# A change to a kernel

A Trainium2 kernel in raw Bass. Each change is traced through the code before it is run; then its result is given, and at the end why.

## The inputs

The reference program's inputs, by name, type and shape:

~~~text
L0_attn_x: float32 [2, 1024, 128]
L0_attn_Wg_w: float32 [128, 128]
L0_attn_Wg_b: float32 [128]
L0_attn_Wr_w: float32 [128, 128]
L0_attn_Wr_b: float32 [128]
L0_attn_Wk_w: float32 [128, 128]
L0_attn_Wk_b: float32 [128]
L0_attn_Wv_w: float32 [128, 128]
L0_attn_Wv_b: float32 [128]
L0_attn_Wo_w: float32 [128, 128]
L0_attn_Wo_b: float32 [128]
L0_attn_mg: float32 [128]
L0_attn_mr: float32 [128]
L0_attn_mk: float32 [128]
L0_attn_mv: float32 [128]
L0_attn_w: float32 [16, 8]
L0_attn_u: float32 [16, 8]
L0_ffn_Wqkv: float32 [6, 128, 3072]
L0_ffn_q_scale: float32 [6, 64]
L0_ffn_k_scale: float32 [6, 64]
L0_ffn_Wo: float32 [6, 1024, 128]
L0_ffn_ln_g: float32 [6, 128]
L0_ffn_ln_b: float32 [6, 128]
L0_ffn_W1: float32 [6, 128, 682]
L0_ffn_b1: float32 [6, 682]
L0_ffn_W2: float32 [6, 341, 128]
L0_ffn_b2: float32 [6, 128]
L0_c: float32 [2, 128]
L0_wmod: float32 [128, 768]
L1_attn_w_qkv: float32 [3072, 128]
L1_attn_w_out: float32 [128, 1024]
L1_attn_rel_bias: float32 [255, 16]
L1_ffn_gate_w: float32 [128, 8]
L1_ffn_w1: float32 [8, 128, 512]
L1_ffn_b1: float32 [8, 512]
L1_ffn_w2: float32 [8, 512, 128]
L1_ffn_b2: float32 [8, 128]
L1_c: float32 [2, 128]
L1_wmod: float32 [128, 768]
~~~

## The kernel

This version passes the check below. Parts that the changes do not touch are left out, as marked.

~~~python
from contextlib import ExitStack
import concourse.bass as bass
import concourse.mybir as mybir
F32 = mybir.dt.float32
BF16 = mybir.dt.bfloat16
F32R = mybir.dt.float32r
U32 = mybir.dt.uint32
ALU = mybir.AluOpType
ACT = mybir.ActivationFunctionType
AX = mybir.AxisListType
P = 128
B = 2
N = 1024
TOK = B * N
CH = 512
NCH = TOK // CH
PAD = 33
LAYERS = 6
HEADS = 16
HD = 64
PAIRS = HEADS // 2
WIN = 32
BLK = 128
WPB = BLK // WIN
SLOTS = TOK // BLK
INNER = HEADS * HD
FF = 341
FB = 3
# ... lines 29 to 34 left out
def build(nc, A, out):
    with ExitStack() as whole:
# ... lines 37 to 40 left out
        bank = whole.enter_context(nc.psum_tensor("bank", [P, 8, CH], F32))
        x_main = sb("x_main", [P, B, N])
        h_in = sb("h_in", [P, B, PAD + N])
        h_mid = sb("h_mid", [P, B, PAD + N])
        ident = sb("ident", [P, P])
        mean_w = sb("mean_w", [P, P])
        eps = sb("eps", [P, 1])
        mod = sb("mod", [P, 2, 6, B])
# ... lines 49 to 60 left out
                S = type("S", (), first_sems)
# ... lines 62 to 112 left out
def time_mixing_and_local(nc, A, sb, sem, bank, ident, mean_w, eps, x_main, h_in, h_mid, mod, gate_a):
    ALL = LAYERS * SLOTS
    PAIR = 2 * BLK
    CHUNKS = ALL // 2
    BLOCKS = SLOTS // 2
    WCH = 6
    WS = 10
    with ExitStack() as ctx:
# ... lines 121 to 132 left out
        mask = buf("mask", [P, 2, PAIRS * HD], BF16)
        ident_b = buf("ident_b", [P, P], BF16)
        center_w = buf("center_w", [P, P])
# ... lines 136 to 138 left out
        qk = buf("qk", [P, 2, 2 * INNER])
        ssq = buf("ssq", [P, 2, 2 * HEADS])
        rn = buf("rn", [P, 2, 2 * HEADS])
        least = buf("least", [P, 2])
# ... lines 143 to 145 left out
        k_t = buf("k_t", [P, 2, PAIRS, WIN + BLK])
# ... lines 147 to 156 left out
        f_gate = buf("f_gate", [P, FB, PAIR])
        f_rstd, f_hid = f_squares, f_gate
        mask_f = f_squares[:, 0:2 * HD].rearrange("p (a k) -> p a k", a=2)
# ... lines 160 to 169 left out
        S = type("S", (), sems)
# ... lines 171 to 176 left out
        STEPS = range(-4, ALL + 5)
# ... lines 178 to 182 left out
        T = type("T", (), t_sems)
        numbers = [s.num for s in (*sems.values(), *t_sems.values())]
        vec = buf("vec", [P, 14])
# ... lines 186 to 189 left out
        neg_b = vec[:, 13:14]
        def rows(t, n):
            return t.rearrange("p (a k) -> p a k", a=n)
        wmod = rows(v_tok[:, :, :, :].rearrange("p a b n -> p (a b n)")[:, 0:2 * 6 * P], 2)
        tm_w = rows(w_1[:, 1, 0:5 * P], 5)
        group_mean_w, g_center, g_mix = (w_2[:, 1, i, :] for i in range(3))
        stat = rows(prob[:, :, :, :, :].rearrange("p a h b k -> p (a h b k)"), NCH)
        mixed = v[:, :, :, :, :].rearrange("p r w h d -> p (r w h d)").rearrange("p (r i n) -> p r i n", r=2, i=4)
# ... lines 198 to 205 stand in the diff
        def live(g):
            return 0 <= g < ALL
        def even(i, back):
            c = (i - back) // 2
            return c if (i - back) % 2 == 0 and 0 <= c < CHUNKS else None
        def tokens(t, g):
            lo = PAD + g % SLOTS // 2 * BLK
# ... lines 213 to 290 left out
        with nc.Block(no_gpsimd_drain=True) as blk:
            @blk.sync
            def _(sp):
# ... lines 294 to 304 left out
                def load_scale(layer, i):
# ... lines 306 to 309 left out
                    if i == 0:
                        sp.dma_start(qk_scale[:, r, 0, :], src.to_broadcast([P, 2 * HD])).then_inc(s_scale[r], 16)
                    else:
                        a, h = (i - 1) // 2, (i - 1) % 2
                        to, at = HD * a + 32 * h, HD * a + 32 - 32 * h
                        sp.dma_start(qk_scale[:, r, 1, to:to + 32], src[:, at:at + 32].to_broadcast([P, 32]))\
                          .then_inc(s_scale[r], 16)
                def load_x(c):
                    if c >= BLOCKS:
                        sp.wait_ge(S.ff_out, c - BLOCKS + 1)
                    if c >= 2:
                        sp.wait_ge(S.staged, c - 1)
                    for f, back in halves:
# ... lines 323 to 328 stand in the diff
                        for par in range(2):
                            lo = HD * par
                            sp.dma_start(v[lo:lo + WIN, g % 2, 0, :, :], v[lo + WIN:lo + 2 * WIN, g % 2, WPB - 1, :, :])\
                              .then_inc(S.look, 16)
                    for par in range(2):
                        lo = HD * par
                        src = v_tok[:, g % 2, par, :].rearrange("p (h d) -> p h d", d=HD)
                        sp.dma_start(v[lo + WIN:lo + 2 * WIN, g % 2, 0, :, :], src[0:WIN]).then_inc(s_v[g % 2], 16)
# ... lines 337 to 364 left out
                sp.dma_start(group_mean_w, A["group_mean"]).then_inc(T.w, 16)
                load_w(0)
                load_w(1)
                sp.dma_start(mask_f, A["mask"]).then_inc(S.mask, 16)
# ... lines 369 to 373 left out
                    load_layer(0, n)
                for k in range(2, WCH):
                    load_w(k)
# ... lines 377 to 389 stand in the diff
                    if live(i + 1):
                        load_v(i + 1)
                    if even(i, 3) is not None:
                        load_f_x(even(i, 3))
# ... lines 394 to 416 left out
            def _(pool):
                def split_low(k):
                    pool.wait_ge(S.w_high, k + 1)
                    pool.tensor_tensor(w_low[:, k % WS, :], w_raw[:, k % 2, :], w_high[:, k % WS, :].bitcast(F32),
                                       ALU.subtract).then_inc(S.w_low, 1)
# ... lines 422 to 438 left out
                def rotate(g, a):
# ... lines 440 to 453 left out
                    pool.tensor_tensor(qr[:, g % 2, half], qr[:, g % 2, half], t_sin[:, :], ALU.add).then_inc(S.rotated, 1)
                def clear_look(g):
                    pool.wait_ge(S.scores, g - 1)
                    pool.memset(k_t[:, g % 2, :, 0:WIN], 0.0).then_inc(S.k_cleared, 1)
                def add_bias(n):
                    if n == 0:
                        pool.wait_ge(T.mod, 3)
                    pool.wait_ge(T.a_mean, n + 1)
                    pool.tensor_scalar(piece(x_main, n), piece(x_main, n), bias_gated[:, n % 2:n % 2 + 1], None, ALU.add)\
# ... lines 463 to 473 stand in the diff
                    add_bias(n)
# ... lines 475 to 496 stand in the diff
                        split_low(k)
                    if live(i + 1):
                        rotate(i + 1, 0)
                    c = even(i, -3)
# ... lines 501 to 514 left out
            def _(pe):
# ... lines 516 to 524 left out
                def project_qk(g, j):
                    if j == 0:
                        pe.wait_ge(S.staged, g // 2 + 1)
                    project(g, ("qk", g, j), WCH * (g // SLOTS) + j).then_inc(S.proj, 1)
                def project_v(g, par):
                    project(g, ("v", g, par), WCH * (g // SLOTS) + 4 + par).then_inc(S.v_proj, 1)
                def turn_qk(g, j):
                    if j % 2 == 0:
                        pe.wait_ge(S.rotated, 2 * g + j // 2 + 1)
                    wait_free(pe, "turn", g, j)
                    for n in range(4):
                        mm = pe.transpose(bank[:, turn_bank("turn", g, j), n * P:(n + 1) * P],
                                          qr[:, g % 2, (4 * j + n) * P:(4 * j + n + 1) * P], ident[:, :])
                    mm.then_inc(S.turned, 1)
# ... lines 539 to 546 stand in the diff
                        pe.wait_ge(S.av_out, 2 * (g - 2) + 1)
                    for par in range(2):
                        pe.matmul(bank[:, score_bank(g, par), :], ident_b[:, :], mask[:, 1 if has_look(g) else 0, :],
                                  start=True, stop=False, skip_group_check=True)
                    for hp in range(PAIRS):
# ... lines 552 to 630 left out
                def modulation(la):
                    pe.wait_ge(T.wmod, 16)
                    pe.wait_ge(T.silu, 1)
                    for j in range(6):
                        mm = pe.matmul(bank[:, 6 + la, j * B:(j + 1) * B], wmod[:, la, j * P:(j + 1) * P], c_silu[:, la, :],
                                       start=True, stop=True)
                    mm.then_inc(T.mod_mm, 1)
                def first_mean(n):
# ... lines 639 to 642 left out
                    pe.matmul(bank[:, n, :], center_w[:, :], piece(x_main, n), start=True, stop=True).then_inc(T.a_mean, 1)
                def first_var(n):
                    pe.wait_ge(T.a_squared, n + 1)
# ... lines 646 to 724 stand in the diff
                            turn_qk(i, j)
                        if live(i + 2):
                            project_qk(i + 2, j)
                    if even(i, 5) is not None:
                        variance(even(i, 5))
                    if live(i - 2):
# ... lines 731 to 753 left out
            def _(act):
                def split_high(k):
                    act.wait_ge(s_w[k % 2], 16 * (k // 2 + 1))
                    wait_place(act, k)
                    act.copy(w_high[:, k % WS, :], w_raw[:, k % 2, :]).then_inc(S.w_high, 1)
                def empty_qk(g, j):
# ... lines 760 to 763 left out
                    act.copy(qk[:, g % 2, j * CH:(j + 1) * CH], bank[:, turn_bank("qk", g, j), :]).then_inc(S.proj_out, 1)
                def square_qk(g):
                    act.wait_ge(S.proj_out, 4 * (g + 1))
                    if g >= 2:
                        act.wait_ge(S.turned, 4 * (g - 1))
                    act.activation(qr[:, g % 2, :], qk[:, g % 2, :], ACT.Square).then_inc(S.squared, 1)
# ... lines 770 to 776 stand in the diff
                    act.wait_ge(S.clamped, g + 1)
                    act.activation(rn[:, g % 2, :], rn[:, g % 2, :], ACT.Ln, bias=least[:, 1:2]).then_inc(S.ln, 1)
                    act.wait_ge(S.ln, g + 1)
                    act.activation(rn[:, g % 2, :], rn[:, g % 2, :], ACT.Exp, scale=-0.5).then_inc(S.inv_norm, 1)
                def empty_v(g, par):
# ... lines 782 to 784 left out
                    act.copy(v_tok[:, g % 2, par, :], bank[:, turn_bank("v", g, par), :]).then_inc(S.v_out, 1)
# ... lines 786 to 828 left out
                def gate(c):
                    layer = c // BLOCKS
                    for j in range(FB):
# ... lines 832 to 835 left out
                        act.activation(f_gate[0:m, j, :], bank[0:m, turn_bank("up", c, j), 0:PAIR], ACT.Gelu,
                                       bias=lvec[0:m, layer % 2, 6 + j:7 + j]).then_inc(S.gated, 1)
                    act.preload_act_table_set("natural_log_exp_and_others")
                def first_square(n):
                    act.wait_ge(T.a_mean, n + 1)
                    act.activation(stat[:, n, :], bank[:, n, :], ACT.Square).then_inc(T.a_squared, 1)
                def first_rstd(n):
                    act.wait_ge(T.a_var, n + 1)
# ... lines 844 to 887 stand in the diff
                act.preload_act_table_set("natural_log_exp_and_others")
                act.wait_ge(T.consts, 4)
# ... lines 890 to 892 left out
                    first_rstd(n)
                act.wait_ge(T.w, 48)
# ... lines 895 to 929 stand in the diff
                            empty_turned(i, j)
                        if live(i + 2):
                            empty_qk(i + 2, j)
                    if live(i - 2):
                        empty_att(i - 2, 0)
                        empty_att(i - 2, 1)
                    if even(i, 5) is not None:
                        inverse_dev(even(i, 5))
                    for k in splits_at(i):
                        if k % WCH < 4:
                            split_high(k)
                    if live(i + 1):
                        empty_v(i + 1, 0)
                    if live(i - 1):
                        empty_prob(i - 1, 0)
                        empty_prob(i - 1, 1)
                    if even(i, 5) is not None:
# ... lines 947 to 952 stand in the diff
                        exponent(i)
                    if even(i, 5) is not None:
# ... lines 955 to 960 stand in the diff
                        if k % WCH >= 4:
                            split_high(k)
            @blk.vector
            def _(dve):
# ... lines 965 to 1028 left out
                def hidden(c, j):
                    n, m = FB * c + j, FROWS[j]
                    dve.wait_ge(S.gated, n + 1)
                    dve.scalar_tensor_tensor(out=f_hid[0:m, j, :], in0=bank[0:m, turn_bank("up", c, j), PAIR:2 * PAIR],
                                             scalar=lvec[0:m, c // BLOCKS % 2, 3 + j:4 + j], in1=f_gate[0:m, j, :],
                                             op0=ALU.add, op1=ALU.mult).then_inc(S.hidden, 1)
                def finish(c):
                    dve.wait_ge(S.down, c + 1)
                    if c % BLOCKS < BLOCKS - 1:
                        dve.wait_ge(s_x[(c + 1) % 2], 32 * ((c + 1) // 2 + 1))
                    dve.scalar_tensor_tensor(out=block(h_in, c),
# ... lines 1040 to 1049 stand in the diff
                    dve.wait_ge(T.gate_steps, 3 * la + 1)
                    dve.tensor_scalar(a, a, -1.0, None, ALU.add).then_inc(T.gate_steps, 1)
                    dve.wait_ge(T.gate_steps, 3 * la + 2)
                    dve.tensor_tensor(g, g, a, ALU.mult).then_inc(T.gate_steps, 1)
                    dve.wait_ge(T.gate_steps, 3 * la + 3)
                    dve.scalar_tensor_tensor(out=g, in0=g, scalar=0.25, in1=a, op0=ALU.max, op1=ALU.mult).then_inc(T.mod, 1)
                def first_scale(n):
                    if n == 0:
                        dve.wait_ge(T.mod, 1)
# ... lines 1059 to 1064 stand in the diff
                        dve.wait_ge(T.proj_g, n - 1)
                        dve.wait_ge(T.mix, 3 * (n - 1))
                    dve.tensor_tensor(diff[:, n % 2, :], piece(h_mid, n, PAD), piece(h_mid, n, PAD, 1), ALU.subtract)\
                       .then_inc(T.diff, 1)
                    dve.wait_ge(T.diff, n + 1)
                def mix(n, i, used):
                    if n >= 2:
                        dve.wait_ge(used, n - 1)
                    share = 5 + (2, 3, 1)[i]
                    dve.scalar_tensor_tensor(out=mixed[:, n % 2, i, :], in0=diff[:, n % 2, :], scalar=vec[:, share:share + 1],
                                             in1=piece(h_mid, n, PAD, 1), op0=ALU.mult, op1=ALU.add).then_inc(T.mix, 1)
                def keys_values(n):
                    if n >= 2:
# ... lines 1078 to 1084 stand in the diff
                        dve.wait_ge(T.decay, 2)
                    else:
                        dve.wait_ge(T.scan, n)
                    dve.wait_ge(T.kv, n + 1)
                    dve.tensor_tensor_scan(acc[:, n, :], decay[:, 1:2].to_broadcast([P, CH]), kv[:, n % 2, :],
                                           0.0 if n < 2 else acc[:, n - 2, CH - 1:CH], ALU.mult, ALU.add).then_inc(T.scan, 1)
                def receive(n):
                    dve.wait_ge(T.scan, n + 1)
                    dve.scalar_tensor_tensor(out=kv[:, n % 2, :], in0=kv[:, n % 2, :], scalar=vec[:, 10:11], in1=acc[:, n, :],
# ... lines 1094 to 1160 stand in the diff
                        shift_scores(i, 0)
                    if even(i, 5) is not None:
                        norm(even(i, 5))
                    if even(i, 6) is not None:
                        finish(even(i, 6))
                    if live(i):
# ... lines 1167 to 1172 stand in the diff
                        for j in range(FB):
                            hidden(even(i, 5), j)
                    if live(i - 2):
                        add_residual(i - 2)
                    if live(i - 1):
# ... lines 1178 to 1180 left out
def full_attention(nc, A, sb, sem, bank, ident, h_in, padded, x_chunk, mod):
    QB = N // P
    PER = B * QB
    UNITS = PAIRS * PER
    HALVES = PAIRS * B
    UPQ = 4
# ... lines 1187 to 1192 left out
    with ExitStack() as ctx:
# ... lines 1194 to 1222 left out
        S = type("S", (), sems)
# ... lines 1224 to 1277 left out
        STEPS = range(UNITS + 2 * UPQ)
        with nc.Block(no_gpsimd_drain=True) as block:
# ... lines 1280 to 1327 left out
            def _(pool):
# ... lines 1329 to 1354 left out
                def add(n):
# ... lines 1356 to 1379 left out
            def _(pe):
# ... lines 1381 to 1426 left out
                def weigh_v(q, s):
# ... lines 1428 to 1432 left out
                    for kb in range(KB // UPQ * s, KB // UPQ * (s + 1)):
                        for a in range(4):
                            rows = slice(32 * a, 32 * a + 32)
# ... lines 1436 to 1442 left out
                def spread_inverse(q):
# ... lines 1444 to 1446 left out
                    for a in range(4):
                        rows = slice(32 * a, 32 * a + 32)
# ... lines 1449 to 1484 left out
            def _(act):
# ... lines 1486 to 1510 left out
                def exponent(u):
# ... lines 1512 to 1518 left out
                    act.activation(prob[:, u % 2, 0, :], bank[:, 0:2, :].rearrange("p a n -> p (a n)"), ACT.Exp,
                                   bias=neg_max[:, u % 2, 0:1], accum_out=sums[:, 0:1]).then_inc(S.probs, 1)
# ... lines 1521 to 1523 left out
                    for part in range(2):
                        act.activation(prob[:, u % 2, 1, CH * part:CH * part + CH], bank[:, 2 + part, :], ACT.Exp,
                                       bias=neg_max[:, u % 2, 1:2], accum_out=sums[:, 1 + part:2 + part]).then_inc(S.probs, 1)
# ... lines 1527 to 1629 left out
def experts(nc, A, sb, sem, bank, ident, h_in, x_main, mod, out):
    CHUNKS = EXPERTS * NCH
    with ExitStack() as ctx:
# ... lines 1633 to 1666 left out
        S = type("S", (), {n: sem(f"s_ex_{n}") for n in names})
# ... lines 1668 to 1676 left out
        with nc.Block(no_gpsimd_drain=True) as block:
            @block.sync
            def _(sp):
# ... lines 1680 to 1705 left out
                rows = out.rearrange("b (t p) d -> p (b t) d", p=P)
# ... lines 1707 to 1717 left out
                def split_low(e):
                    r = e % 2
                    pool.wait_ge(S.w_high, 2 * e + 1)
                    pool.tensor_tensor(w1_low[:, r, :], w1[:, r, :], w1_high[:, r, :].bitcast(F32), ALU.subtract)\
                        .then_inc(S.w_low, 1)
                    pool.wait_ge(S.w_high, 2 * e + 2)
                    pool.tensor_tensor(w2_low[:, r, :, :], w2[:, r, :, :], w2_high[:, r, :, :].bitcast(F32), ALU.subtract)\
                        .then_inc(S.w_low, 1)
# ... lines 1726 to 1794 left out
                def split_high(e):
                    r = e % 2
                    act.wait_ge(s_w1[r], 16 * (e // 2 + 1))
                    if e >= 2:
                        act.wait_ge(S.up, EFB * NCH * (e - 1))
                    act.copy(w1_high[:, r, :], w1[:, r, :]).then_inc(S.w_high, 1)
                    act.wait_ge(s_w2[r], 16 * (e // 2 + 1))
                    if e >= 2:
                        act.wait_ge(S.down, NCH * (e - 1))
                    act.copy(w2_high[:, r, :, :], w2[:, r, :, :]).then_inc(S.w_high, 1)
# ... lines 1805 to 1927 left out
    scale = np.power(base[None, :], power[:, None]).astype(f)
    qk = np.stack([scale * f(8.0), f(1.0) / scale], 1)
# ... lines 1930 to 1936 left out
    key = np.arange(HD)
# ... lines 1938 to 1940 left out
    mask = np.where(np.stack([start, allowed], 1), f(0), f(-1e30)).astype(f)
# ... lines 1942 to 2005 left out
~~~

## The check

Each version is built for the chip and then run in the instruction-level simulator with its race detector on. The run must end, and the outputs must be finite and agree with the reference within bounds. A version can fail by a data race, a semaphore race, a deadlock, NaN or inf, wrong values, a read of memory that it has not written, or a refusal by the build. The simulator fills memory that was never written with NaN and refuses most reads of bytes that still belong to an earlier tile.

## Change 1, to the kernel above

~~~diff
--- before.py
+++ after.py
@@ -198,8 +198,13 @@
         diff, key = (rows(q_t[:, i, :, :].rearrange("p h t -> p (h t)"), 2) for i in range(2))
         acc = rows(prob_t[:, :, :, :].rearrange("p r h t -> p (r h t)"), NCH)
         kv = rows(w_o[:, 1, :, :].rearrange("p h t -> p (h t)"), 2)
-        gates = rows(qk[:, 0, :], NCH)
-        g_stat = rows(qk[:, 1, :], NCH)
+        gates = mixed[:, :, 3, :]
+        g_stat = stat
+        b_stat = f_gate[:, 0:2, :].rearrange("p a t -> p (a t)")
+        KEY, VALUE = (0, 0, 0, 0), (1, 1, 1, 1)
+        RECEIVE, GATE = (2, 2, 0, 0), (3, 3, 1, 1)
+        GROUP_MEAN, GROUP_VAR = (4, 4, 2, 2), (5, 5, 7, 7)
+        OUTPUT, SECOND_VAR = (6, 6, 0, 0), (3, 3, 1, 1)
         def piece(t, n, lead=0, back=0):
             lo = lead + n // 2 * CH - back
             return t[:, n % 2, lo:lo + CH]
@@ -323,6 +328,9 @@
                         sp.dma_start(x_s[f, c % 2, :, :], block(h_in, c, back, f)).then_inc(s_x[c % 2], 16)
                 def load_v(g):
                     sp.wait_ge(S.v_out, 2 * (g + 1))
+                    if g == 0:
+                        sp.wait_ge(S.cleared, 5)
+                        sp.wait_ge(T.sum, NCH)
                     if g >= 2:
                         sp.wait_ge(S.av, g - 1)
                     if has_look(g):
@@ -377,13 +385,14 @@
                 sp.wait_ge(T.out, 2)
                 load_x(0)
                 load_x(1)
-                sp.wait_ge(T.out, NCH)
                 for i in STEPS:
                     for layer in range(1, LAYERS):
                         for j, at in enumerate((-13, -12, -9, -7, -5, -3)):
                             if i == SLOTS * layer + at:
                                 load_w(WCH * layer + j)
                     if even(i, -5) is not None and even(i, -5) >= 2:
+                        if even(i, -5) == BLOCKS // 2:
+                            sp.wait_ge(T.out, NCH)
                         load_x(even(i, -5))
                     if live(i + 2) and has_look(i + 2):
                         look_back(i + 2)
@@ -463,11 +472,16 @@
                         .then_inc(T.biased, 1)
                 def bound_exponent(n):
                     pool.wait_ge(T.e, n + 1)
-                    pool.tensor_scalar(gates[:, n, :], gates[:, n, :], 3e38, None, ALU.min).then_inc(T.e_min, 1)
+                    pool.tensor_scalar(gates[:, n % 2, :], gates[:, n % 2, :], 3e38, None, ALU.min).then_inc(T.e_min, 1)
                 pool.memset(mean_w[:, :], 1.0 / P).then_inc(T.consts, 1)
                 pool.memset(eps[:, :], LN_EPS).then_inc(T.consts, 1)
                 pool.memset(h_in[:, :, 0:PAD], 0.0).then_inc(T.consts, 1)
                 pool.memset(h_mid[:, :, 0:PAD - 1], 0.0).then_inc(T.consts, 1)
+                pool.memset(least[:, 0:1], -1e-24).then_inc(S.cleared, 1)
+                pool.wait_ge(S.cleared, 1)
+                pool.memset(least[:, 1:2], 1e-24).then_inc(S.cleared, 1)
+                pool.wait_ge(S.cleared, 2)
+                pool.memset(k_t[:, :, :, 0:WIN], 0.0).then_inc(S.cleared, 1)
                 split_low(0)
                 split_low(1)
                 for n in range(NCH):
@@ -475,22 +489,21 @@
                 pool.wait_ge(S.tables, 32)
                 scale_tables(0)
                 scale_tables(1)
-                for n in range(NCH):
-                    bound_exponent(n)
-                    split_low(2 + n)
+                bound_exponent(0)
+                split_low(2)
+                bound_exponent(1)
+                split_low(3)
+                split_low(4)
+                bound_exponent(2)
+                split_low(5)
                 stage(0)
+                bound_exponent(3)
                 stage(1)
                 pool.wait_ge(T.proj_g, NCH)
                 pool.memset(h_mid[:, :, PAD - 1:PAD], 0.0).then_inc(T.h_cleared, 1)
-                pool.wait_ge(T.out, NCH)
-                pool.memset(k_t[:, :, :, 0:WIN], 0.0).then_inc(S.cleared, 1)
                 for par in range(2):
-                    pool.wait_ge(S.cleared, par + 1)
+                    pool.wait_ge(S.cleared, par + 3)
                     pool.memset(v[HD * par:HD * par + WIN, :, 0, :, :], 0.0).then_inc(S.cleared, 1)
-                pool.wait_ge(S.cleared, 3)
-                pool.memset(least[:, 0:1], -1e-24).then_inc(S.cleared, 1)
-                pool.wait_ge(S.cleared, 4)
-                pool.memset(least[:, 1:2], 1e-24).then_inc(S.cleared, 1)
                 for i in STEPS:
                     late = [k for k in splits_at(i - 1) if k % WCH >= 4]
                     for k in late[0:1]:
@@ -539,8 +552,9 @@
                 def scores(g):
                     pe.wait_ge(S.turn_out, 4 * (g + 1))
                     if g == 0:
-                        pe.wait_ge(S.cleared, 3)
+                        pe.wait_ge(S.cleared, 5)
                         pe.wait_ge(S.cast, 3)
+                        pe.wait_ge(T.b_scaled, NCH)
                     if g >= 1:
                         pe.wait_ge(S.shifted, 2 * g)
                     if g >= 2:
@@ -646,79 +660,133 @@
                     if n >= 2:
                         pe.wait_ge(T.a_ln, n - 1)
                     pe.matmul(bank[:, 4 + n % 2, :], mean_w[:, :], stat[:, n, :], start=True, stop=True).then_inc(T.a_var, 1)
-                def mix_project(n, i, emptied, done):
+                def project_mixed(n, i, o, done):
+                    pe.wait_ge(T.mix, 3 * n + i + 1)
+                    pe.matmul(bank[:, o, :], tm_w[:, (2, 3, 1)[i], :], mixed[:, n % 2, i, :], start=True, stop=True)\
+                      .then_inc(done, 1)
+                def project_key(n):
                     if n == 0:
-                        pe.wait_ge(T.a_scaled, i + 1)
+                        pe.wait_ge(T.a_scaled, 1)
+                    elif n < 3:
+                        pe.wait_ge(T.key, n)
                     else:
-                        pe.wait_ge(emptied, n)
-                    pe.wait_ge(T.mix, 3 * n + i + 1)
-                    pe.matmul(bank[:, i, :], tm_w[:, (2, 3, 1)[i], :], mixed[:, n % 2, i, :], start=True, stop=True)\
-                      .then_inc(done, 1)
+                        pe.wait_ge(T.rw, 3)
+                    project_mixed(n, 0, KEY[n], T.proj_k)
+                def project_value(n):
+                    if n == 0:
+                        pe.wait_ge(T.a_scaled, 2)
+                    elif n < 3:
+                        pe.wait_ge(T.kv, n)
+                    else:
+                        pe.wait_ge(T.e, 3)
+                    project_mixed(n, 1, VALUE[n], T.proj_v)
+                def project_receptance(n):
+                    if n == 0:
+                        pe.wait_ge(T.a_scaled, 3)
+                    elif n == 1:
+                        pe.wait_ge(T.rw, 1)
+                    else:
+                        pe.wait_ge(T.key, n + 1)
+                    project_mixed(n, 2, RECEIVE[n], T.proj_r)
                 def project_gate(n):
                     if n == 0:
                         pe.wait_ge(T.a_scaled, 4)
                         pe.wait_ge(T.made, 2)
+                    elif n == 1:
+                        pe.wait_ge(T.e, 1)
                     else:
-                        pe.wait_ge(T.e, n)
-                    pe.matmul(bank[:, 3, :], tm_w[:, 0, :], piece(h_mid, n, PAD, 1), start=True, stop=False)
-                    pe.matmul(bank[:, 3, :], g_mix, diff[:, n % 2, :], start=False, stop=True).then_inc(T.proj_g, 1)
+                        pe.wait_ge(T.kv, n + 1)
+                    pe.matmul(bank[:, GATE[n], :], tm_w[:, 0, :], piece(h_mid, n, PAD, 1), start=True, stop=False)
+                    pe.matmul(bank[:, GATE[n], :], g_mix, diff[:, n % 2, :], start=False, stop=True).then_inc(T.proj_g, 1)
                 def group_mean(n):
                     if n == 0:
                         pe.wait_ge(T.a_ln, 3)
+                    elif n == 2:
+                        pe.wait_ge(T.rw, 2)
                     else:
                         pe.wait_ge(T.gated, n)
                     pe.wait_ge(T.rw, n + 1)
-                    pe.matmul(bank[:, 4, :], g_center, kv[:, n % 2, :], start=True, stop=True).then_inc(T.g_mean, 1)
+                    pe.matmul(bank[:, GROUP_MEAN[n], :], g_center, kv[:, n % 2, :], start=True, stop=True).then_inc(T.g_mean, 1)
                 def group_var(n):
                     if n == 0:
                         pe.wait_ge(T.a_ln, 4)
                         pe.wait_ge(T.w, 48)
+                    elif n == 2:
+                        pe.wait_ge(T.mod_out, 2)
                     else:
                         pe.wait_ge(T.g_ln, n)
                     pe.wait_ge(T.g_squared, n + 1)
-                    pe.matmul(bank[:, 5, :], group_mean_w, g_stat[:, n, :], start=True, stop=True).then_inc(T.g_var, 1)
+                    pe.matmul(bank[:, GROUP_VAR[n], :], group_mean_w, g_stat[:, n, :], start=True, stop=True).then_inc(T.g_var, 1)
                 def project_output(n):
-                    if n >= 1:
+                    if n == 0:
+                        pe.wait_ge(T.mod_out, 1)
+                    elif n == 2:
+                        pe.wait_ge(T.rw, 4)
+                    else:
                         pe.wait_ge(T.b_scaled, n)
-                    else:
-                        pe.wait_ge(T.mod_out, 1)
                     pe.wait_ge(T.gated, n + 1)
-                    pe.matmul(bank[:, 6, :], tm_w[:, 4, :], kv[:, n % 2, :], start=True, stop=True).then_inc(T.o, 1)
+                    pe.matmul(bank[:, OUTPUT[n], :], tm_w[:, 4, :], kv[:, n % 2, :], start=True, stop=True).then_inc(T.o, 1)
                 def second_mean(n):
                     pe.wait_ge(T.x, n + 1)
-                    pe.matmul(bank[:, 6, :], center_w[:, :], piece(x_main, n), start=True, stop=True).then_inc(T.b_mean, 1)
+                    pe.matmul(bank[:, OUTPUT[n], :], center_w[:, :], piece(x_main, n), start=True, stop=True).then_inc(T.b_mean, 1)
                 def second_var(n):
-                    if n >= 1:
+                    if n == 0:
+                        pe.wait_ge(T.e, 2)
+                    elif n == 2:
+                        pe.wait_ge(T.e, 4)
+                    else:
                         pe.wait_ge(T.b_ln, n)
-                    else:
-                        pe.wait_ge(T.mod_out, 2)
                     pe.wait_ge(T.b_squared, n + 1)
-                    pe.matmul(bank[:, 7, :], mean_w[:, :], stat[:, n, :], start=True, stop=True).then_inc(T.b_var, 1)
+                    pe.matmul(bank[:, SECOND_VAR[n], :], mean_w[:, :], b_stat, start=True, stop=True).then_inc(T.b_var, 1)
                 for n in range(NCH):
                     first_mean(n)
                 modulation(0)
                 for n in range(NCH):
                     first_var(n)
                 modulation(1)
-                for s in range(NCH + 2):
-                    if s >= 2:
-                        project_output(s - 2)
-                    if 1 <= s <= NCH:
-                        group_mean(s - 1)
-                    if s < NCH:
-                        mix_project(s, 0, T.key, T.proj_k)
-                    if s >= 2:
-                        second_mean(s - 2)
-                    if s < NCH:
-                        mix_project(s, 1, T.kv, T.proj_v)
-                    if 1 <= s <= NCH:
-                        group_var(s - 1)
-                    if s >= 2:
-                        second_var(s - 2)
-                    if s < NCH:
-                        mix_project(s, 2, T.rw, T.proj_r)
-                        project_gate(s)
-                pe.wait_ge(T.b_scaled, NCH)
+                project_key(0)
+                project_value(0)
+                project_receptance(0)
+                project_gate(0)
+                group_mean(0)
+                project_key(1)
+                project_value(1)
+                group_var(0)
+                project_receptance(1)
+                project_gate(1)
+                project_output(0)
+                group_mean(1)
+                second_mean(0)
+                group_var(1)
+                second_var(0)
+                project_key(2)
+                project_value(2)
+                project_output(1)
+                project_receptance(2)
+                second_mean(1)
+                second_var(1)
+                project_gate(2)
+                group_mean(2)
+                project_key(3)
+                project_value(3)
+                group_var(2)
+                project_receptance(3)
+                project_gate(3)
+                pe.wait_ge(T.b_scaled, 2)
+                for i in STEPS:
+                    if i == -1:
+                        group_mean(3)
+                        project_output(2)
+                        second_mean(2)
+                        group_var(3)
+                        second_var(2)
+                    if i == 0:
+                        project_output(3)
+                        second_mean(3)
+                        second_var(3)
+                    for j in range(4):
+                        if live(i):
+                            turn_qk(i, j)
                 for i in STEPS:
                     for j in range(4):
                         if live(i):
@@ -770,7 +838,7 @@
                 def invert_norms(g):
                     act.wait_ge(S.sumsq, g + 1)
                     if g == 0:
-                        act.wait_ge(S.cleared, 5)
+                        act.wait_ge(S.cleared, 2)
                     if g >= 2:
                         act.wait_ge(S.normed, g - 1)
                     act.activation(rn[:, g % 2, :], ssq[:, g % 2, :], ACT.Relu, bias=least[:, 0:1]).then_inc(S.clamped, 1)
@@ -844,44 +912,44 @@
                     act.activation(stat[:, n, :], bank[:, 4 + n % 2, :], ACT.Ln, bias=eps[:, :]).then_inc(T.a_ln, 1)
                     act.wait_ge(T.a_ln, n + 1)
                     act.activation(stat[:, n, :], stat[:, n, :], ACT.Exp, scale=-0.5).then_inc(T.a_rstd, 1)
-                def first_shift(n):
-                    act.wait_ge(T.a_scaled, n + 1)
-                    act.activation(piece(h_mid, n, PAD), stat[:, n, :], ACT.Identity, bias=mod[:, 0, 0, n % 2:n % 2 + 1])\
-                       .then_inc(T.h, 1)
                 def keys(n):
                     if n >= 2:
                         act.wait_ge(T.kv, n - 1)
                     act.wait_ge(T.proj_k, n + 1)
-                    act.activation(key[:, n % 2, :], bank[:, 0, :], ACT.Identity, bias=vec[:, 2:3]).then_inc(T.key, 1)
+                    act.activation(key[:, n % 2, :], bank[:, KEY[n], :], ACT.Identity, bias=vec[:, 2:3]).then_inc(T.key, 1)
                 def gate_exponent(n):
                     if n == 0:
                         act.wait_ge(T.neg_b, 1)
+                    if n >= 2:
+                        act.wait_ge(T.sum, n - 1)
                     act.wait_ge(T.proj_g, n + 1)
-                    act.activation(gates[:, n, :], bank[:, 3, :], ACT.Exp, bias=neg_b, scale=-1.0).then_inc(T.e, 1)
+                    act.activation(gates[:, n % 2, :], bank[:, GATE[n], :], ACT.Exp, bias=neg_b, scale=-1.0).then_inc(T.e, 1)
                 def gate_log(n):
                     act.wait_ge(T.e_min, n + 1)
-                    act.activation(gates[:, n, :], gates[:, n, :], ACT.Ln, bias=1.0).then_inc(T.log, 1)
+                    act.activation(gates[:, n % 2, :], gates[:, n % 2, :], ACT.Ln, bias=1.0).then_inc(T.log, 1)
                 def group_square(n):
                     act.wait_ge(T.g_mean, n + 1)
-                    act.activation(g_stat[:, n, :], bank[:, 4, :], ACT.Square).then_inc(T.g_squared, 1)
+                    act.activation(g_stat[:, n, :], bank[:, GROUP_MEAN[n], :], ACT.Square).then_inc(T.g_squared, 1)
                 def group_log(n):
                     act.wait_ge(T.g_var, n + 1)
-                    act.activation(g_stat[:, n, :], bank[:, 5, :], ACT.Ln, bias=eps[:, :]).then_inc(T.g_ln, 1)
+                    act.activation(g_stat[:, n, :], bank[:, GROUP_VAR[n], :], ACT.Ln, bias=eps[:, :]).then_inc(T.g_ln, 1)
                 def group_rstd(n):
                     act.wait_ge(T.sum, n + 1)
                     act.activation(g_stat[:, n, :], g_stat[:, n, :], ACT.Exp, scale=-1.0).then_inc(T.g_rstd, 1)
                 def second_square(n):
+                    if n >= 1:
+                        act.wait_ge(T.out, n)
                     act.wait_ge(T.b_mean, n + 1)
-                    act.activation(stat[:, n, :], bank[:, 6, :], ACT.Square).then_inc(T.b_squared, 1)
+                    act.activation(b_stat, bank[:, OUTPUT[n], :], ACT.Square).then_inc(T.b_squared, 1)
                 def second_log(n):
                     act.wait_ge(T.b_var, n + 1)
-                    act.activation(stat[:, n, :], bank[:, 7, :], ACT.Ln, bias=eps[:, :]).then_inc(T.b_ln, 1)
+                    act.activation(b_stat, bank[:, SECOND_VAR[n], :], ACT.Ln, bias=eps[:, :]).then_inc(T.b_ln, 1)
                 def second_rstd(n):
                     act.wait_ge(T.b_ln, n + 1)
-                    act.activation(stat[:, n, :], stat[:, n, :], ACT.Exp, scale=-0.5).then_inc(T.b_rstd, 1)
+                    act.activation(b_stat, b_stat, ACT.Exp, scale=-0.5).then_inc(T.b_rstd, 1)
                 def second_shift(n):
                     act.wait_ge(T.b_scaled, n + 1)
-                    act.activation(piece(h_in, n, PAD), stat[:, n, :], ACT.Identity, bias=mod[:, 0, 3, n % 2:n % 2 + 1])\
+                    act.activation(piece(h_in, n, PAD), b_stat, ACT.Identity, bias=mod[:, 0, 3, n % 2:n % 2 + 1])\
                        .then_inc(T.out, 1)
                 act.wait_ge(T.c, 16)
                 act.activation(c_silu[:, :, :], c_t[:, :, :], ACT.Silu).then_inc(T.silu, 1)
@@ -895,35 +963,41 @@
                 act.activation(decay[:, 0:1], vec[:, 9:10], ACT.Exp).then_inc(T.decay, 1)
                 act.wait_ge(T.decay, 1)
                 act.activation(decay[:, 1:2], decay[:, 0:1], ACT.Exp, scale=-1.0).then_inc(T.decay, 1)
-                for n in range(NCH):
-                    first_shift(n)
-                for b in range(B):
-                    act.wait_ge(T.h, 3 + b)
-                    act.copy(h_mid[:, b, PAD - 1:PAD], h_mid[:, b, PAD + N - 1:PAD + N]).then_inc(T.wrap, 1)
                 split_high(0)
                 split_high(1)
-                for s in range(NCH + 2):
-                    if 1 <= s <= NCH:
-                        group_square(s - 1)
-                    if s < NCH:
-                        keys(s)
-                    if s >= 2:
-                        second_square(s - 2)
-                    if 1 <= s <= NCH:
-                        group_log(s - 1)
-                    if s >= 2:
-                        second_log(s - 2)
-                    if 1 <= s <= NCH:
-                        group_rstd(s - 1)
-                    if s >= 2:
-                        second_rstd(s - 2)
-                    if s < NCH:
-                        gate_exponent(s)
-                    if s >= 2:
-                        second_shift(s - 2)
-                    if s < NCH:
-                        gate_log(s)
-                        split_high(2 + s)
+                keys(0)
+                gate_exponent(0)
+                gate_log(0)
+                split_high(2)
+                group_square(0)
+                keys(1)
+                group_log(0)
+                group_rstd(0)
+                gate_exponent(1)
+                gate_log(1)
+                group_square(1)
+                second_square(0)
+                group_log(1)
+                second_log(0)
+                group_rstd(1)
+                second_rstd(0)
+                split_high(3)
+                second_shift(0)
+                keys(2)
+                split_high(4)
+                second_square(1)
+                second_log(1)
+                second_rstd(1)
+                second_shift(1)
+                gate_exponent(2)
+                split_high(5)
+                group_square(2)
+                keys(3)
+                gate_log(2)
+                group_log(2)
+                group_rstd(2)
+                gate_exponent(3)
+                gate_log(3)
                 for i in STEPS:
                     for j in range(4):
                         if live(i):
@@ -947,6 +1021,11 @@
                         shift_norm(even(i, 5))
                     if live(i + 2):
                         square_qk(i + 2)
+                    if i == -2:
+                        group_square(3)
+                        second_square(2)
+                        group_log(3)
+                        second_log(2)
                     if live(i + 1):
                         empty_v(i + 1, 1)
                     if live(i):
@@ -955,6 +1034,15 @@
                         gate(even(i, 5))
                     if live(i + 2):
                         invert_norms(i + 2)
+                    if i == -2:
+                        group_rstd(3)
+                        second_rstd(2)
+                        second_shift(2)
+                    if i == -1:
+                        second_square(3)
+                        second_log(3)
+                        second_rstd(3)
+                        second_shift(3)
                     if even(i, 4) is not None:
                         square(even(i, 4))
                     for k in splits_at(i):
@@ -1040,10 +1128,11 @@
                                              in0=bank[:, turn_bank("down", c, 0), 0:PAIR].rearrange("p (b t) -> p b t", b=B),
                                              scalar=lvec[:, c // BLOCKS % 2, 2:3], in1=block(h_mid, c),
                                              op0=ALU.add, op1=ALU.add).then_inc(S.ff_out, 1)
+                def empty_modulation(la):
+                    dve.wait_ge(T.mod_mm, la + 1)
+                    dve.tensor_copy(mod[:, la, :, :].rearrange("p j b -> p (j b)"), bank[:, 6 + la, 0:12]).then_inc(T.mod_out, 1)
                 def modulation(la):
                     scales, g, a = mod[:, la, 1::3, :], mod[:, la, 2::3, :], gate_a[:, la, :, :]
-                    dve.wait_ge(T.mod_mm, la + 1)
-                    dve.tensor_copy(mod[:, la, :, :].rearrange("p j b -> p (j b)"), bank[:, 6 + la, 0:12]).then_inc(T.mod_out, 1)
                     dve.wait_ge(T.mod_out, la + 1)
                     dve.tensor_scalar(scales, scales, 1.0, None, ALU.add).then_inc(T.mod, 1)
                     dve.tensor_scalar(a, g, 0.0, 2.0, ALU.is_ge, ALU.mult).then_inc(T.gate_steps, 1)
@@ -1059,6 +1148,12 @@
                     dve.wait_ge(T.a_rstd, n + 1)
                     dve.scalar_tensor_tensor(out=stat[:, n, :], in0=bank[:, n, :], scalar=mod[:, 0, 1, n % 2:n % 2 + 1],
                                              in1=stat[:, n, :], op0=ALU.mult, op1=ALU.mult).then_inc(T.a_scaled, 1)
+                    dve.wait_ge(T.a_scaled, n + 1)
+                    dve.tensor_scalar(piece(h_mid, n, PAD), stat[:, n, :], mod[:, 0, 0, n % 2:n % 2 + 1], None, ALU.add)\
+                       .then_inc(T.h, 1)
+                def wrap(b):
+                    dve.wait_ge(T.h, 3 + b)
+                    dve.tensor_copy(h_mid[:, b, PAD - 1:PAD], h_mid[:, b, PAD + N - 1:PAD + N]).then_inc(T.wrap, 1)
                 def differ(n):
                     dve.wait_ge(T.wrap, n + 1 if n < 2 else 2)
                     if n >= 2:
@@ -1078,7 +1173,7 @@
                         dve.wait_ge(T.o, n - 1)
                     dve.wait_ge(T.key, n + 1)
                     dve.wait_ge(T.proj_v, n + 1)
-                    dve.scalar_tensor_tensor(out=kv[:, n % 2, :], in0=bank[:, 1, :], scalar=vec[:, 3:4], in1=key[:, n % 2, :],
+                    dve.scalar_tensor_tensor(out=kv[:, n % 2, :], in0=bank[:, VALUE[n], :], scalar=vec[:, 3:4], in1=key[:, n % 2, :],
                                              op0=ALU.add, op1=ALU.mult).then_inc(T.kv, 1)
                 def scan(n):
                     if n == 0:
@@ -1094,67 +1189,96 @@
                                              op0=ALU.mult, op1=ALU.add).then_inc(T.wkv, 1)
                     dve.wait_ge(T.wkv, n + 1)
                     dve.wait_ge(T.proj_r, n + 1)
-                    dve.scalar_tensor_tensor(out=kv[:, n % 2, :], in0=bank[:, 2, :], scalar=vec[:, 1:2], in1=kv[:, n % 2, :],
+                    dve.scalar_tensor_tensor(out=kv[:, n % 2, :], in0=bank[:, RECEIVE[n], :], scalar=vec[:, 1:2], in1=kv[:, n % 2, :],
                                              op0=ALU.add, op1=ALU.mult).then_inc(T.rw, 1)
                 def add_logs(n):
                     dve.wait_ge(T.g_ln, n + 1)
                     dve.wait_ge(T.log, n + 1)
-                    dve.scalar_tensor_tensor(out=g_stat[:, n, :], in0=g_stat[:, n, :], scalar=0.5, in1=gates[:, n, :],
+                    dve.scalar_tensor_tensor(out=g_stat[:, n, :], in0=g_stat[:, n, :], scalar=0.5, in1=gates[:, n % 2, :],
                                              op0=ALU.mult, op1=ALU.add).then_inc(T.sum, 1)
                 def group_norm(n):
                     dve.wait_ge(T.g_rstd, n + 1)
-                    dve.tensor_tensor(kv[:, n % 2, :], bank[:, 4, :], g_stat[:, n, :], ALU.mult).then_inc(T.gated, 1)
+                    dve.tensor_tensor(kv[:, n % 2, :], bank[:, GROUP_MEAN[n], :], g_stat[:, n, :], ALU.mult).then_inc(T.gated, 1)
                 def add_output(n):
                     if n == 0:
                         dve.wait_ge(T.mod, 2)
                     dve.wait_ge(T.biased, n + 1)
                     dve.wait_ge(T.o, n + 1)
-                    dve.scalar_tensor_tensor(out=piece(x_main, n), in0=bank[:, 6, :], scalar=mod[:, 0, 2, n % 2:n % 2 + 1],
+                    dve.scalar_tensor_tensor(out=piece(x_main, n), in0=bank[:, OUTPUT[n], :], scalar=mod[:, 0, 2, n % 2:n % 2 + 1],
                                              in1=piece(x_main, n), op0=ALU.mult, op1=ALU.add).then_inc(T.x, 1)
                 def second_scale(n):
                     dve.wait_ge(T.b_rstd, n + 1)
-                    dve.scalar_tensor_tensor(out=stat[:, n, :], in0=bank[:, 6, :], scalar=mod[:, 0, 4, n % 2:n % 2 + 1],
-                                             in1=stat[:, n, :], op0=ALU.mult, op1=ALU.mult).then_inc(T.b_scaled, 1)
+                    dve.scalar_tensor_tensor(out=b_stat, in0=bank[:, OUTPUT[n], :], scalar=mod[:, 0, 4, n % 2:n % 2 + 1],
+                                             in1=b_stat, op0=ALU.mult, op1=ALU.mult).then_inc(T.b_scaled, 1)
                 dve.wait_ge(T.ident, 16)
                 dve.wait_ge(T.consts, 4)
                 dve.tensor_tensor(center_w[:, :], ident[:, :], mean_w[:, :], ALU.subtract).then_inc(T.center, 1)
+                empty_modulation(0)
                 modulation(0)
                 for n in range(NCH):
                     first_scale(n)
+                for b in range(B):
+                    wrap(b)
+                differ(0)
+                mix(0, 0, T.proj_k)
+                mix(0, 1, T.proj_v)
+                mix(0, 2, T.proj_r)
                 dve.wait_ge(T.w, 48)
                 dve.tensor_tensor(g_center, ident[:, :], group_mean_w, ALU.subtract).then_inc(T.made, 1)
                 dve.tensor_scalar(g_mix, tm_w[:, 0, :], vec[:, 5:6], None, ALU.mult).then_inc(T.made, 1)
                 dve.tensor_scalar(neg_b, vec[:, 0:1], -1.0, None, ALU.mult).then_inc(T.neg_b, 1)
                 dve.wait_ge(T.mod, 2)
                 dve.tensor_scalar(bias_gated[:, :], mod[:, 0, 2, :], vec[:, 4:5], None, ALU.mult).then_inc(T.mod, 1)
-                modulation(1)
-                for s in range(NCH + 2):
-                    if s < NCH:
-                        differ(s)
-                        mix(s, 0, T.proj_k)
-                    if s >= 2:
-                        add_output(s - 2)
-                    if s < NCH:
-                        mix(s, 1, T.proj_v)
-                        mix(s, 2, T.proj_r)
-                        keys_values(s)
-                        scan(s)
-                    if 1 <= s <= NCH:
-                        add_logs(s - 1)
-                    if s < NCH:
-                        receive(s)
-                    if s >= 2:
-                        second_scale(s - 2)
-                    if 1 <= s <= NCH:
-                        group_norm(s - 1)
-                dve.wait_ge(S.mask, 16)
-                for i in range(2):
-                    dve.tensor_copy(mask[:, i, :].rearrange("p (a k) -> p a k", a=PAIRS),
-                                    mask_f[:, i:i + 1, :].to_broadcast([P, PAIRS, HD])).then_inc(S.cast, 1)
-                dve.tensor_copy(ident_b[:, :], ident[:, :]).then_inc(S.cast, 1)
+                keys_values(0)
+                scan(0)
+                receive(0)
+                differ(1)
+                mix(1, 0, T.proj_k)
+                mix(1, 1, T.proj_v)
+                mix(1, 2, T.proj_r)
+                empty_modulation(1)
+                keys_values(1)
+                add_logs(0)
+                scan(1)
+                receive(1)
+                group_norm(0)
+                differ(2)
+                add_output(0)
+                mix(2, 0, T.proj_k)
+                mix(2, 1, T.proj_v)
+                mix(2, 2, T.proj_r)
+                add_logs(1)
+                group_norm(1)
+                second_scale(0)
+                add_output(1)
+                keys_values(2)
+                scan(2)
+                receive(2)
+                second_scale(1)
+                differ(3)
+                mix(3, 0, T.proj_k)
+                mix(3, 1, T.proj_v)
+                mix(3, 2, T.proj_r)
+                keys_values(3)
+                add_logs(2)
+                scan(3)
+                receive(3)
+                group_norm(2)
+                add_output(2)
                 for i in STEPS:
+                    if i == -1:
+                        add_logs(3)
+                        second_scale(2)
                     if live(i + 1):
                         normalise(i + 1)
+                    if i == -1:
+                        group_norm(3)
+                        add_output(3)
+                        dve.wait_ge(S.mask, 16)
+                        for a in range(2):
+                            dve.tensor_copy(mask[:, a, :].rearrange("p (a k) -> p a k", a=PAIRS),
+                                            mask_f[:, a:a + 1, :].to_broadcast([P, PAIRS, HD])).then_inc(S.cast, 1)
+                        dve.tensor_copy(ident_b[:, :], ident[:, :]).then_inc(S.cast, 1)
                     if live(i - 1):
                         sum_probs(i - 1)
                     if live(i):
@@ -1167,6 +1291,9 @@
                         shift_scores(i, 1)
                     if live(i + 2):
                         sum_squares(i + 2)
+                    if i == -1:
+                        second_scale(3)
+                        modulation(1)
                     if live(i - 1):
                         norm_att(i - 1, 0)
                     if even(i, 5) is not None:
~~~

### Trace

1. The diff, hunk by hunk:
 - Aliases: `gates` moves from `qk` to `mixed[:, :, 3, :]` (2 slots). `g_stat` becomes `stat`. `b_stat` lies in `f_gate`. Eight bank tables (KEY to SECOND_VAR) are new.
 - SP: `load_v(0)` gains waits on `S.cleared` 5 and `T.sum` 4. `T.out` 4 moves to chunk `BLOCKS // 2` of `load_x`.
 - Pool: `least` and `k_t` are cleared earlier, the splits are interleaved with `bound_exponent`, and the `v` clears wait for `par + 3`.
 - PE: `scores(0)` waits for `S.cleared` 5 and `T.b_scaled` 4. The projections are split into functions, the prologue is listed by hand, and its tail sits in a STEPS loop.
 - ACT: `first_shift` and the wrap leave, the gate gets a wait on `T.sum`, and the tail moves into steps -2 and -1.
 - DVE: the shift and `wrap` arrive, `empty_modulation` is split off, and the tail moves into step -1.

2. Are the new banks free when the prologue rewrites them?
 - Banks 0 to 3: `project_key(1)` writes bank 0 after `T.key` 1, `project_value(1)` bank 1 after `T.kv` 1, `project_receptance(1)` bank 2 after `T.rw` 1, and `project_gate(1)` bank 3 after `T.e` 1. Each wait names the sole reader.
 - `second_var(0)` takes bank 3 after `T.e` 2.
 - n=2: `project_receptance(2)` takes bank 0 after `T.key` 3, and `project_gate(2)` bank 1 after `T.kv` 3. `group_mean(2)` takes bank 2 after `T.rw` 2.
 - n=3: key takes bank 0 after `T.rw` 3, value bank 1 after `T.e` 3, receptance bank 0 after `T.key` 4, and gate bank 1 after `T.kv` 4.
 - Bank 7 is written by `group_var(2)` after `T.mod_out` 2, so the second modulation has been read.
 The Trainium skill's PSUM page makes any two engines in one bank and quadrant a collision, and these waits keep the readers apart from the writers.

3. Does `stat`, now shared with `g_stat`, get overwritten too early? `group_square(0)` waits for `T.g_mean` 1. That matmul waits for `T.rw` 1, which the DVE raises after all four `first_scale` calls and their `T.h` waits in `wrap`. `wrap(0)` waits for 3 and `wrap(1)` for 4, so every read of the old `stat` has completed. Closed by `dve.wait_ge(T.h, 3 + b)`.

4. Does `gates` in `mixed[:, :, 3, :]` collide with the `v` clears? The clears touch `v[..., :, 0, ...]`, which is index i=0 of `mixed`, while gates are i=3. They run after `pool.wait_ge(T.proj_g, NCH)`, and PE matmuls complete in program order, so the `mixed` i=0 reads are over. The slot reuse at n=2 waits for `T.sum` 1, the reader of slot 0. `load_v(0)` waits for `T.sum` 4. No overlap remains.

5. `S.cleared`: Pool raises it to 1, 2, 3 with the two `least` memsets and `k_t`, then waits for 3 and 4 around the two `v` clears, ending at 5. `invert_norms` waits for 2, `scores` for 5. The counts agree.

6. Does `b_stat` survive from one n to the next? `second_square(n)` for n ≥ 1 waits for `T.out` n, the last reader of the previous one. `second_var` reads it after `b_squared`, and the log waits for `b_var`. It ends before `gate`, which first rewrites `f_gate` at step 5. Consistent.

7. Now the PE steps. The added text is `pe.wait_ge(T.b_scaled, 2)`, then `for i in STEPS:` with the i == -1 and i == 0 blocks, then `for j in range(4): if live(i): turn_qk(i, j)`. Directly after, the context lines hold `for i in STEPS: for j in range(4): if live(i):` and the unprinted-in-diff body continues `turn_qk(i, j)`, `if live(i + 2): project_qk(i + 2, j)`. So there are two complete STEPS loops. The first covers i = -4 to ALL+4 (ALL = 6·16 = 96) and holds no `project_qk` at all. The second starts only after the first has issued 4·96 turns.

8. Can the first loop advance? At i = -4, -3, -2 it issues nothing. At i = -1 it issues `group_mean(3)`, `project_output(2)` and `second_mean(2)`, whose waits (`T.gated` 3, `T.rw` 4, `T.x` 3) are met by the DVE prologue ending in `add_output(2)`. Next is `group_var(3)`: it waits for `T.g_ln` 3 and `T.g_squared` 4.

9. Who raises `T.g_squared` to 4? Only ACT's `group_square(3)`, in its step i == -2. Earlier in that same ACT step stands `if live(i + 2): empty_qk(i + 2, j)`, that is `empty_qk(0, j)`, which copies the bank that `project_qk(0, j)` fills; its wait lines 760 to 763 are left out. The next ACT entry `square_qk(0)` is printed, and waits for `S.proj_out` 4. If `empty_qk` waits for `S.proj`, ACT stops there; `project_qk(0, 0)` lives in the second PE loop at i = -2.

10. Is there another route if that hidden wait were absent? PE's first loop at i = 0 also reaches `turn_qk(0, 0)`, with the printed `pe.wait_ge(S.rotated, 2 * g + j // 2 + 1)`, value 1. `S.rotated` comes only from `rotate(0, 0)` on rotated q/k data whose projection PE has not issued. Even if that were met, the doubled `turn_qk` calls would need `S.rotated` up to 2·96 before any `project_qk`. PE, a queue that completes matmuls in order, cannot skip forward to its second loop. So PE waits on ACT and Pool, and both wait on work queued behind PE's own wait.

11. Weighing. The bank, `stat`, `gates`, `b_stat` and `S.cleared` checks closed. The certain fault on every schedule is the duplicated PE loop: PE is expected to stop at `group_var(3)` with `S.proj` still 0, ACT at step -2 and DVE at `sum_squares(0)` behind it. No race was found ahead of that point, though `stage` and the hidden pieces of `wait_free` are not printed. The forecast is a run that never ends.

Verdict before the run: it deadlocks (chance of passing: 3 in 100).

### Result

The version failed with a data race.

~~~text
RaceCondition: Single-core race (core 0)
READ(lt_vec) without proper synchronization with prior op WRITE(lt_vec) that updates s_tm_w to 32, but this READ only waited on s_tm_w >= 0. The prior op is SDMA packets on HWDGE queue of SP (qSPDynamicHW) engines 0,1,2,3,4,5,6,7,8,9,10,11,12,13,14,15 (#8 on engine 0).
Prior Instruction I-60 :  SP DMACopy out=[dt.float32@lt_vec_set:[[14, 128], [1, 11]]] in=[dt.float32@in_tm_vec_dram_set:[[11, 128], [1, 11]]] queue=qSPDynamicHW mode=Copy oob_is_err=True cce_op=AluOpType.bypass single_packet=False ant_dge_precooked=True  update:S[s_tm_w]+=16
Current Instruction I-33427 : DVE TensorScalarPtr wait:S[s_tm_diff]>=1 out=[dt.float32@lt_v_set:[[4096, 128], [1, 512]]] in=[dt.float32@lt_q_t_set:[[2048, 128], [1, 512]], dt.float32@lt_vec_set+7:[[14, 128], [1, 1]], dt.float32@h_mid_set+32:[[2114, 128], [1, 512]]] op0=AluOpType.mult reverse0=False op1=AluOpType.add reverse1=False apply_transpose=False is_tensor_scalar_addr=False is_scalar_tensor_tensor=True is_tensor_tensor_scan=False negate_second_output=False  update:S[s_tm_mix]++1
~~~

## Trying a fix

The message names a DVE read of `vec` at column 7 that had waited for `s_tm_w` >= 0, while the SP load of `vec` raises it to 32. In `mix(0, 0, T.proj_k)`, `share` is 5 + 2 = 7. The change lists `differ(0)` and three `mix(0, ...)` calls above `dve.wait_ge(T.w, 48)`; formerly that wait preceded every mix. Their `T.diff` wait says nothing about the load. The columns 8 and 6 are exposed likewise, and likely `tm_w` in `project_key(0)`. The wait must precede the first mix; 48 stays, since 32 can mix increments of several loads. One DVE wait covers all three mixes and, through `T.mix`, PE. The doubled PE loop of steps 7 to 10 is a second fault and is merged into one.

~~~diff
--- before.py
+++ after.py
@@ -788,8 +788,4 @@
                         if live(i):
                             turn_qk(i, j)
-                for i in STEPS:
-                    for j in range(4):
-                        if live(i):
-                            turn_qk(i, j)
                         if live(i + 2):
                             project_qk(i + 2, j)
@@ -1221,8 +1217,8 @@
                     wrap(b)
                 differ(0)
+                dve.wait_ge(T.w, 48)
                 mix(0, 0, T.proj_k)
                 mix(0, 1, T.proj_v)
                 mix(0, 2, T.proj_r)
-                dve.wait_ge(T.w, 48)
                 dve.tensor_tensor(g_center, ident[:, :], group_mean_w, ALU.subtract).then_inc(T.made, 1)
                 dve.tensor_scalar(g_mix, tm_w[:, 0, :], vec[:, 5:6], None, ALU.mult).then_inc(T.made, 1)
~~~

All `vec` reads on DVE now follow `T.w` 48, as do the PE reads of `tm_w` behind `T.mix`. The old code had the wait ahead of every mix, so no cycle should arise. With one PE loop, `project_qk(0, j)` at step -2 precedes `group_var(3)` at step -1, so ACT can reach `group_square(3)`. The main risk is a bank or buffer conflict between the tail and `project_qk`, whose bank choice and `wait_free` are not printed. Chance of passing: 72 in 100.

The patched version failed with a data race.

~~~text
RaceCondition: Serialization hazard (Pool instruction with Q7 core 0 writing SBUF partitions 64-79 then Pool instruction with Q7 core 4 writing SBUF partitions 64-79): the earlier instruction is Pool instruction #35 and engine Pool is only synchronized with Pool instructions through #34 when the current instruction issues; two Q7 cores both reading, or both writing, the same 16 SBUF partitions at the same time can corrupt data and hang the Pool engine (seen on trn2 hardware). Make the Pool engine wait for the earlier instruction's completion before it issues the current one.
Earlier instruction:
I-2031 :  PL Memset wait:S[s_lt_cleared]>=4 out=[dt.float32@lt_v_set+262144:[[4096, 32], [2048, 2], [1, 512]]] mode=Const constant=0  update:S[s_lt_cleared]++1
Current instruction:
[cut]
~~~

### A second try, on top of the first

The race on `vec` is gone; another fault that it hid now shows. The earlier instruction is Pool #35, the memset of `v[HD * par:HD * par + WIN, ...]` with `par` 1: it waits for `S.cleared` 4 and starts at partition 64, so Q7 core 0 serves partitions 64-79. The current instruction is cut; core 4 writes those partitions there, so likely it covers all 128, at the start of the steps. Pool is synchronized only through #34. Formerly the waits for 3 and 4 around the `least` memsets followed the `v` clears; the change moved those memsets ahead and left nothing after the last clear. The repair is a Pool wait for 5 after the loop: two `least`, one `k_t` and two `v` clears make 5.

~~~diff
--- before.py
+++ after.py
@@ -505,4 +505,5 @@
                     pool.wait_ge(S.cleared, par + 3)
                     pool.memset(v[HD * par:HD * par + WIN, :, 0, :, :], 0.0).then_inc(S.cleared, 1)
+                pool.wait_ge(S.cleared, 5)
                 for i in STEPS:
                     late = [k for k in splits_at(i - 1) if k % WCH >= 4]
~~~

The wait sits between the last `v` clear and every later Pool instruction, so core 4 cannot write while core 0 still does. Its five increments all come from earlier Pool memsets that need nothing further, so it cannot deadlock, and no count changes. What remains is a fault later in the steps, where the PE tail meets banks and buffers chosen in left-out lines; the run had not shown those to be clean. Chance of passing: 77 in 100.

The patched version passed the check.

The pass confirms the three edits together: `T.w` 48 before the mixes, one PE loop, and `S.cleared` 5 after the `v` clears; the patched version was not run on a chip. No run tested the loop merge alone, so the hang is not proven. Both waits cure their faults. The second try's "likely covers all 128" rests on the cut part of the message and on left-out lines, and the first try's remark on `tm_w` rests on left-out loads.

## Why change 1 failed

The deciding rule, from the first message, is that a read of data loaded by an SP DMA needs a wait covering the write. The Trainium skill's DMA page adds that only the full increment means the data has landed and that completion is not FIFO per issuing engine. A chip could therefore read stale shares, however early the DMA was issued; that is not run. Before the change the DVE's own wait stood above its whole loop, and `first_shift`, after ACT's wait, made `h_mid`.

The second race has its own rule, in its message and on the Trainium skill's GPSIMD page: consecutive Pool instructions are no barrier between Q7 cores. The cores are counted from the operand's start partition, so an operand that starts further down puts different cores on the same partitions. Before the change, Pool's wait ahead of the first `least` memset held back everything after the last `v` clear.

The trace in hindsight. Step 1 summarised the DVE hunk as shift, `wrap` and tail moves, and no step visited the new order `differ(0)`, `mix(0, 0, T.proj_k)`, then `dve.wait_ge(T.w, 48)`. The printed `mix` names `vec[:, share:share + 1]`, and the removed loop stood after that wait, so the printed kernel and the diff show a read moved past a wait on loads. That `vec` is one of those loads is shown by the message, since its load is in left-out lines.

Step 11's "No race was found ahead of that point" reflects that gap: `mix(0, 0, ...)` comes long before `group_var(3)`. Ranking the hang first was wrong as well, since the DVE meets this read in its prologue.

Step 5 counted `S.cleared` to 5 and checked the readers on ACT and PE. It did not ask what Pool itself waits for after the last clear, although the diff removes two Pool waits from exactly that place.

The doubled loop in steps 7 to 10 is real text: two STEPS loops on PE, the first with `turn_qk` and no `project_qk`. The patched version lacks it, because the repair deletes the extra inner loop and the second `for i in STEPS:`. That it would have hung is not run; step 10's `S.rotated` limit of 2·96 = 192 recounts correctly.

To carry over. When instructions are reordered, as in a prologue unrolled by hand, check each engine's first read of DMA-loaded data, scalar operands included, against a wait on the load. That wait may be the engine's own or may reach it through another engine's semaphore, so check also whether a producer moved from another engine used to carry that order. When Pool work is moved away, check also whether its waits used to order the Pool instructions that stay.
